# A change to a kernel

A Trainium2 kernel in raw Bass. Each change is traced through the code before it is run; then its result is given, and at the end why.

## The inputs

The reference program's inputs, by name, type and shape:

~~~text
L0_attn_x: float32 [32, 256, 128]
L0_attn_Wq: float32 [128, 128]
L0_attn_bq: float32 [128]
L0_attn_Wk: float32 [128, 128]
L0_attn_bk: float32 [128]
L0_attn_Wv: float32 [128, 128]
L0_attn_bv: float32 [128]
L0_attn_Wo: float32 [128, 128]
L0_attn_bo: float32 [128]
L0_attn_prior_lambda: float32 []
L0_ffn_gate_w: float32 [12, 128]
L0_ffn_expert_bias: float32 [12]
L0_ffn_w1: float32 [8, 256, 128]
L0_ffn_w2: float32 [8, 128, 256]
~~~

## The kernel

This version passes the check below. Parts that the changes do not touch are left out, as marked.

~~~python
from contextlib import ExitStack
import concourse.bass as bass
from concourse import mybir
F32 = mybir.dt.float32
F32R = mybir.dt.float32r
BF16 = mybir.dt.bfloat16
I32 = mybir.dt.int32
ALU = mybir.AluOpType
ACT = mybir.ActivationFunctionType
AX = mybir.AxisListType
P = 128
def wait(eng, sem, value):
    if not (isinstance(value, int) and value <= 0):
        eng.wait_ge(sem, value)
def alone(eng, waits_met):
    eng.sem_inc(waits_met, 1)
def bc(ap, axis, n):
    ap = ap.unsqueeze(axis)
    shape = list(ap.shape)
    shape[axis] = n
    return ap.broadcast_to(shape)
def build(nc, x, wq, bq, wk, bk, wv, bv, wo, bo, lam, gate, ebias, w1, w2, ident, tri, prior, out, reach):
    N, D = x.shape
    E = gate.shape[1]
    FE = w1.shape[1] // 256
    L = prior.shape[0]
    H, HD = 16, 8
    TILES = N // P
    NBATCH = N // L
    G, J = 4, 4
    KT = L // P
    QSCALE = float(HD) ** -0.5
    EPS = 1e-5
    LOWEST = -3.0e38
    SEG = ((0, 8), (8, 8), (16, 16), (32, 16), (48, 16), (0, 16), (16, 16), (32, 16), (48, 8), (56, 8))
    NSEG = len(SEG)
    HALF = 5
    TS = max(n for _, n in SEG)
    GS = 256
    groups = [(2 * n * P + FE * (GS - 1)) // GS for _, n in SEG]
    NG = max(groups)
    SLOTS = NG * GS
    FAR = float(8 * SLOTS)
    MAGIC = float(2 ** 23)
    WE = 1024
    RX, RY = 6, 4
    def through(counts):
        total = [0]
        for c in counts:
            total.append(total[-1] + c)
        return total
# ... lines 52 to 54 left out
    PHASES = {2: (2, 4), 10: (3, 5), 18: (4, 6), 20: (5, None), 26: (6, 7), 30: (7, 8), NBATCH: (8, None)}
    ADDS = {-1: (0, 2, 8), 0: (1, 0, 4), 1: (1, 4, 8), 3: (2, 0, 4), 4: (2, 4, 8), 5: (2, 8, 12), 6: (2, 12, 16),
# ... lines 57 to 59 left out
    def landed(q):
        return sum(32 * SEG[i][1] for i in range(q % 2, q + 1, 2))
    assert D == P and FE * 256 == w1.shape[1] and KT == 2 and G * J == H and E == 12 and FE == 8
    sizes = sorted(set(groups))
    xg_all = {(n, i): nc.dram_tensor(f"xg{n}_{i}", (n * GS, 2 * D), BF16).ap() for n in sizes for i in range(2)}
    yg_all = {(n, i): nc.dram_tensor(f"yg{n}_{i}", (n * GS + 16, D), F32).ap() for n in sizes for i in range(2)}
    xg = [xg_all[n, q % 2] for q, n in enumerate(groups)]
    yg = [yg_all[n, q % 2] for q, n in enumerate(groups)]
    with ExitStack() as ctx:
        def sb(name, shape, dt=F32):
            return ctx.enter_context(nc.sbuf_tensor(name, shape, dt))
        def sem(name):
            return ctx.enter_context(nc.semaphore(name))
# ... lines 73 to 76 left out
        y_back = big[:].rearrange("p (t c d) -> p t c d", c=2, d=D)
        probs = sb("probs", [P, 2, J, 2 * L])
        w_all = sb("w_all", [P, FE * WE], BF16)
        gate_t = sb("gate_t", [P, E])
# ... lines 81 to 153 left out
        lam_b = sb("lam_b", [P, 1])
        prior_f = sb("prior_f", [P, KT, L])
        prior_hi = sb("prior_hi", [P, KT, L], F32R)
        prior_lo = sb("prior_lo", [P, KT, L], F32R)
# ... lines 158 to 163 left out
        a_xt_lo = sb("a_xt_lo", [P, L], BF16)
        q_op = sb("q_op", [P, 2, G, L], BF16)
        k_op = sb("k_op", [P, 2, G, L], BF16)
        q_sel = sb("q_sel", [P, 2, 2 * L], BF16)
# ... lines 168 to 176 left out
        o_lo = sb("o_lo", [P, L], BF16)
        o_b = sb("o_b", [P, KT, D])
        banks = ctx.enter_context(nc.psum_tensor("banks", [P, 8, 512], F32))
        x_in = [sem(f"x_in{s}") for s in range(HALF)]
        consts_in, w1_in, w2_in, gate_in, attn_in = (
            sem("consts_in"), sem("w1_in"), sem("w2_in"), sem("gate_in"), sem("attn_in"))
        zero_in = {k: sem(f"zero_in{k[0]}_{k[1]}") for k in xg_all}
        out_stored = sem("out_stored")
        pool_set, dve_set, pool_split, ffn_ready, tri_ready, attn_ready, attn_pool_ready, bias_turned, bias_ready = (
            sem("pool_set"), sem("dve_set"), sem("pool_split"), sem("ffn_ready"), sem("tri_ready"), sem("attn_ready"),
            sem("attn_pool_ready"), sem("bias_turned"), sem("bias_ready"))
        waits_met = sem("waits_met")
        R = {n: sem(f"r_{n}") for n in (
            "stats_done aggr_done eps_added rstd_done xn_ready xn_turned xtf_ready gate_done hi_done split_done "
            "step gap_ready tanh_ready weights_ready chosen_ready ranked_done ranks_read "
            "owners_ready slots_ready zero_added").split()}
        C = {n: sem(f"c_{n}") for n in (
            "up_done hi_ready lo_ready down_done y_ready").split()}
        scattered = [sem(f"scattered{i}") for i in range(2)]
        cols_in = [sem(f"cols_in{i}") for i in range(RX)]
        y_out = [sem(f"y_out{i}") for i in range(RY)]
        gathered = [sem(f"gathered{t}") for t in range(TS)]
        combined = sem("combined")
        A = {n: sem(f"a_{n}") for n in (
            "stats_done var_ready rstd_ready rstd_step norm_step xn_ready xn_turned xt_hi_ready xt_ready "
            "k_done k_sel_ready k_ready q_done q_sel_ready q_ready v_done v_ready "
            "raw_done max_done max_step cols_ready cols_turned shift_ready "
            "st_done exp_done pv_done ot_ready ot_turned rden_step o_ready "
            "on_turned o_hi_ready o_ready2 proj_done biased x_added").split()}
        def tile_cols(t, n=1):
            return x_all[:, bass.ds(t * D, n * D)]
        block = ctx.enter_context(nc.Block())
        @block.sync
        def _(sp):
            x_tiles = x.rearrange("(n p) d -> p n d", p=P)
            xv = x_all[:].rearrange("p (n d) -> p n d", d=D)
            def load_x(q):
                t0, nt = SEG[q]
                sp.dma_start(xv[:, t0:t0 + nt, :], x_tiles[:, t0:t0 + nt, :]).then_inc(x_in[q], 16)
            load_x(0)
            sp.dma_start(ident_f[:], ident).then_inc(consts_in, 16)
            sp.dma_start(tri_f[:], tri).then_inc(consts_in, 16)
            sp.dma_start(gate_t[:], gate).then_inc(gate_in, 16)
            sp.dma_start(ebias_b[:], ebias.broadcast_to([P, E])).then_inc(gate_in, 16)
            def clear(n, i):
                sp.dma_start(xg_all[n, i].rearrange("(n p) c -> p n c", p=P),
                             bc(zeros[:], 1, 2 * n)).then_inc(zero_in[n, i], 16)
                sp.dma_start(yg_all[n, i][n * GS:n * GS + 16, :], zeros[0:16, :].bitcast(F32)).then_inc(zero_in[n, i], 16)
            load_x(1)
            sp.wait_ge(pool_set, 1)
            clear(sizes[0], 0)
            sp.dma_start(big[:, 0:FE * 256], w1).then_inc(w1_in, 16)
            sp.dma_start(big[:, FE * 256:], w2).then_inc(w2_in, 16)
            clear(sizes[0], 1)
            for n, w in enumerate((wq, wk, wv, wo)):
# ... lines 232 to 236 left out
            sp.dma_start(lam_b[:], lam.broadcast_to([P, 1])).then_inc(attn_in, 16)
            sp.dma_start(prior_f[:], prior.rearrange("(t p) c -> p t c", p=P)).then_inc(attn_in, 16)
            load_x(2)
            clear(sizes[1], 0)
# ... lines 241 to 243 left out
            def load_cols(q, g):
                n = G0[q] + g
                if g == 0:
                    sp.wait_ge(scattered[q % 2], landed(q))
                wait(sp, C["up_done"], n + 1 - RX)
                sp.dma_start_transpose(x_cols[:, n % RX], xg[q][g * GS:(g + 1) * GS, :]).then_inc(cols_in[n % RX], 16)
            def store_y(q, g):
                n = G0[q] + g
                if g == 0 and q >= 2:
                    sp.wait_ge(combined, T0[q - 1])
                wait(sp, C["y_ready"], n + 1)
                rows = yg[q][g * GS:(g + 1) * GS, :]
                sp.dma_start(rows.rearrange("(j p) d -> p j d", p=P), y_rows[:, n % RY]).then_inc(y_out[n % RY], 16)
            def store_out(q):
                t0, nt = SEG[q]
                sp.wait_ge(combined, T0[q + 1])
                sp.dma_start(out_tiles[:, t0:t0 + nt, :], xv[:, t0:t0 + nt, :]).then_inc(out_stored, 16)
            out_tiles = out.rearrange("(n p) d -> p n d", p=P)
            AHEAD = RX + 3
# ... lines 263 to 275 left out
        U, Y, GR, TF = (0, 1), (2, 3), 4, 7
        ST, MX, PV, M = (0, 1), (2, 3), (4, 5), (6, 7)
        RK = 256
        @block.tensor
        def _(pe):
            def turn_tokens(q, k):
                m = K0[q] + k
                wait(pe, R["xn_ready"], m + 1)
                wait(pe, R["xtf_ready"], m)
                for t in range(4):
                    mm = pe.transpose(banks[:, TF, bass.ts(t, P)], xn[:, 4 * k + t, :], ident_f[:])
                mm.then_inc(R["xn_turned"], 1)
            def gate_logits(q, k):
                m = K0[q] + k
                wait(pe, R["xtf_ready"], m + 1)
                if k == 0:
                    wait(pe, R["ranks_read"], q)
                for t in range(4):
                    mm = pe.matmul(banks[:, GR, bass.ts(4 * k + t, E)], xt_f[:, k % 2, bass.ts(t, P)], gate_t[:],
                                   start=True, stop=True)
                mm.then_inc(R["gate_done"], 1)
            def count_ranks(q):
                nt = SEG[q][1]
                wait(pe, R["chosen_ready"], q + 1)
                if q == 0:
                    pe.wait_ge(tri_ready, 1)
                pe.matmul(banks[:, GR, RK:RK + nt * E], tri_h[:], chosen[:, 0:nt * E], start=True, stop=False,
                          skip_group_check=True)
                for k in range(1, nt + 1):
                    mm = pe.matmul(banks[:, GR, RK + k * E:RK + (nt + 1) * E], ones_h[:],
                                   chosen[:, 0:(nt + 1 - k) * E], start=False, stop=k == nt, skip_group_check=True)
                mm.then_inc(R["ranked_done"], 1)
            def route(q):
                nk = SEG[q][1] // 4
                for k in range(nk):
                    turn_tokens(q, k)
                    if k >= 1:
                        gate_logits(q, k - 1)
                gate_logits(q, nk - 1)
                count_ranks(q)
            def load_owner(q, g):
                return pe.value_load(owner[0:1, q % 4, g:g + 1], min_val=0, max_val=(FE - 1) * WE)
            def up(q, g, e):
                n = G0[q] + g
                pe.wait_ge(cols_in[n % RX], 16 * (n // RX + 1))
                wait(pe, C["hi_ready"], n - 1)
                hi, lo = x_cols[:, n % RX, 0, :], x_cols[:, n % RX, 1, :]
                for c in range(2):
                    o = banks[:, U[n % 2], bass.ts(c, GS)]
                    w_hi = w_all[:, bass.ds(e + c * P, P)]
                    w_lo = w_all[:, bass.ds(e + 256 + c * P, P)]
                    pe.matmul(o, w_hi, hi, start=True, stop=False)
                    pe.matmul(o, w_hi, lo, start=False, stop=False)
                    mm = pe.matmul(o, w_lo, hi, start=False, stop=True)
                mm.then_inc(C["up_done"], 1)
            def down(q, g, e):
                n = G0[q] + g
                wait(pe, C["lo_ready"], n + 1)
                wait(pe, C["y_ready"], n - 1)
                for c in range(2):
                    w_hi = w_all[:, bass.ds(e + 512 + c * P, P)]
                    w_lo = w_all[:, bass.ds(e + 768 + c * P, P)]
                    for j in range(2):
                        o = banks[:, Y[n % 2], bass.ts(j, P)]
                        cols = bass.ds(c * GS + j * P, P)
                        pe.matmul(o, h_hi[:, n % 4, cols], w_hi, start=c == 0 and j == 0, stop=False,
                                  skip_group_check=True)
                        pe.matmul(o, h_hi[:, n % 4, cols], w_lo, start=False, stop=False, skip_group_check=True)
                        mm = pe.matmul(o, h_lo[:, n % 4, cols], w_hi, start=False, stop=c == 1, skip_group_check=True)
                mm.then_inc(C["down_done"], 1)
            def experts(q, nxt=None):
                held = {}
                ng = groups[q]
                nk = SEG[nxt][1] // 4 if nxt else 0
                pe.wait_ge(R["owners_ready"], q + 1)
                for g in range(ng + 2):
                    if g < ng:
                        held[g] = load_owner(q, g)
                        up(q, g, held[g])
                    if g >= 2:
                        down(q, g - 2, held.pop(g - 2))
                    if 6 <= g < 6 + nk:
                        turn_tokens(nxt, g - 6)
                    if 7 <= g < 7 + nk:
                        gate_logits(nxt, g - 7)
                    if nk and g == 14:
                        count_ranks(nxt)
            def banks_left(b):
                pe.wait_ge(A["exp_done"], 16 * b)
                pe.wait_ge(A["max_done"], 16 * b + 10 if b < NBATCH else 16 * b)
                pe.wait_ge(A["ot_ready"], 2 * b - 1)
                wait(pe, A["shift_ready"], 2 * b + 1 if b < NBATCH else 2 * b)
                wait(pe, A["biased"], b - 1)
            def banks_back(q, nxt=None):
                pe.wait_ge(C["hi_ready"], G0[q + 1])
                pe.wait_ge(C["y_ready"], G0[q + 1])
                if nxt:
                    pe.wait_ge(R["xtf_ready"], K0[nxt + 1])
                    pe.wait_ge(R["ranks_read"], nxt + 1)
# ... lines 375 to 384 left out
            for which in range(2):
                for g in range(G):
                    mm = pe.matmul(banks[:, M[1], G * which + g:G * which + g + 1],
                                   bias_f[:, which, J * g:J * g + J, :].rearrange("p j c -> p (j c)"),
                                   ident_f[0:1, 0:1], start=True, stop=True)
            mm.then_inc(bias_turned, 1)
            pe.wait_ge(bias_ready, 1)
            def project(o, w_hi, w_lo, g2, done):
                for k in range(2):
                    g = 2 * g2 + k
                    cols = o[:, bass.ts(k, L)]
                    wh = w_hi[:, J * g:J * g + J, :].rearrange("p j c -> p (j c)")
                    wl = w_lo[:, J * g:J * g + J, :].rearrange("p j c -> p (j c)")
                    pe.matmul(cols, wh, a_xt_hi[:], start=True, stop=False)
                    pe.matmul(cols, wh, a_xt_lo[:], start=False, stop=False)
                    mm = pe.matmul(cols, wl, a_xt_hi[:], start=False, stop=True)
                mm.then_inc(done, 1)
            def raw_half(par, v, k):
                gp, qt, j = v // 8, v % 8 // 4, v % 4
                r, g = 32 * j, 2 * gp + k
                return pe.matmul(banks[:, MX[v % 2], bass.ts(k, L)],
                                 q_op[r:r + 32, par, g, bass.ts(qt, P)], k_op[r:r + 32, par, g, :],
                                 start=True, stop=True)
            def score_half(par, u, k):
                gp, kt, j = u // 8, u % 8 // 4, u % 4
                r, g = 32 * j, 2 * gp + k
                return pe.matmul(banks[:, ST[u % 2], bass.ts(k, L)], k_op[r:r + 32, par, g, bass.ts(kt, P)],
                                 q_op[r:r + 32, par, g, :], start=k == 0, stop=True, skip_group_check=True)
            def four_scores(b, par, u, rb, rpar, v):
                if rb is not None:
                    wait(pe, A["q_ready"], 2 * rb + v // 8 + 1)
                    wait(pe, A["k_ready"], 2 * rb + v // 8 + 1)
                if b is not None:
                    wait(pe, A["shift_ready"], 2 * b + u // 8 + 1)
                for k in range(2):
                    for i in range(2):
                        if b is not None:
                            if k == 0:
                                wait(pe, A["exp_done"], 16 * b + u + i - 1)
                            score_half(par, u + i, k)
                        if rb is not None:
                            if k == 0:
                                wait(pe, A["max_done"], 16 * rb + v + i - 1)
                            mm = raw_half(rpar, v + i, k)
                            if k == 1:
                                mm.then_inc(A["raw_done"], 1)
            def add_prior(u):
                kt = u % 8 // 4
                o = banks[:, ST[u % 2], :].rearrange("p (k c) -> p k c", k=2)
                c0, c1 = max(0, kt * P - reach), min(L, kt * P + P + reach)
                pe.matmul(o[:, :, c0:c1], ident_r[:], bc(prior_hi[:, kt, c0:c1], 1, 2),
                          start=False, stop=True, skip_group_check=True)
                mm = pe.matmul(o[:, :, c0:c1], ident_r[:], bc(prior_lo[:, kt, c0:c1], 1, 2),
                               start=False, stop=True, skip_group_check=True)
                mm.then_inc(A["st_done"], 1)
            def weighted(b, par, w):
                gp, kt, k = w // 4, w % 4 // 2, w % 2
                wait(pe, A["exp_done"], 16 * b + 4 * (w // 2) + 4)
                if w == 0:
                    wait(pe, A["v_ready"], b + 1)
                    wait(pe, A["ot_ready"], 2 * b - 1)
                if w == 4:
                    wait(pe, A["ot_ready"], 2 * b)
                for j in range(J):
                    mm = pe.matmul(banks[32 * j:32 * j + 32, PV[gp], bass.ts(k, L)],
                                   v_op[:, par, kt, J * (2 * gp + k) + j, :],
                                   probs[:, w // 2 % 2, j, bass.ts(k, L)],
                                   start=kt == 0 and k == 0, stop=kt == 1, skip_group_check=True)
                mm.then_inc(A["pv_done"], 1)
            def turn_cols(b, par, gp):
                wait(pe, A["cols_ready"], 2 * b + gp + 1)
                o = banks[:, M[1], :].bitcast(BF16)
                for k in range(2):
                    for qt in range(KT):
                        mm = pe.transpose(o[:, bass.ts(2 * k + qt, P)],
                                          max_cols[:, gp, k, qt].rearrange("p j c -> p (j c)"), ident_h[:])
                mm.then_inc(A["cols_turned"], 1)
            def turn(b, par, ahead=True, main=True, behind=True):
                nxt = 1 - par
                for s in range(8):
                    rb, rpar, v = (b, par, 2 * s + 10) if s < 3 else (b + 1, nxt, 2 * s - 6)
                    raws = main if s < 3 else ahead
                    four_scores(b if main else None, par, 2 * s, rb if raws else None, rpar, v)
                    if main:
                        add_prior(2 * s)
                        add_prior(2 * s + 1)
                    if s == 0:
                        if behind:
                            weighted(b - 1, nxt, 6)
                        if ahead:
                            wait(pe, A["xn_ready"], b + 2)
                            wait(pe, A["biased"], b - 1)
                            for t in range(KT):
                                mm = pe.transpose(banks[:, M[0], bass.ts(t, P)], a_xn[:, t, :], ident_f[:])
                            mm.then_inc(A["xn_turned"], 1)
                    if s == 1:
                        if behind:
                            weighted(b - 1, nxt, 7)
                        if ahead:
                            wait(pe, A["shift_ready"], 2 * b + 1)
                            wait(pe, A["xt_ready"], b + 2)
                            project(banks[:, M[1], :], wk_hi, wk_lo, 0, A["k_done"])
                            project(banks[:, M[0], :], wq_hi, wq_lo, 0, A["q_done"])
                    if s == 2:
                        if main:
                            weighted(b, par, 0)
                        if ahead:
                            wait(pe, A["k_ready"], 2 * b + 3)
                            project(banks[:, M[1], :], wk_hi, wk_lo, 1, A["k_done"])
                            wait(pe, A["q_ready"], 2 * b + 3)
                            project(banks[:, M[0], :], wq_hi, wq_lo, 1, A["q_done"])
                    if s == 3:
                        if main:
                            weighted(b, par, 1)
                            if ahead:
                                wait(pe, A["k_ready"], 2 * b + 4)
                            turn_cols(b, par, 1)
                        if ahead:
                            wait(pe, A["q_ready"], 2 * b + 4)
                            for t in range(KT):
                                o = banks[:, M[0], bass.ts(t, P)]
                                pe.matmul(o, a_xt_hi[:, bass.ts(t, P)], wv_hi[:], start=True, stop=False)
                                pe.matmul(o, a_xt_hi[:, bass.ts(t, P)], wv_lo[:], start=False, stop=False)
                                mm = pe.matmul(o, a_xt_lo[:, bass.ts(t, P)], wv_hi[:], start=False, stop=True)
                            mm.then_inc(A["v_done"], 1)
                    if s == 4:
                        if main:
                            weighted(b, par, 2)
                        if behind:
                            wait(pe, A["ot_ready"], 2 * b)
                            wait(pe, A["o_ready2"], b - 1)
                            wait(pe, A["shift_ready"], 2 * b + 2 if main else 2 * b)
                            for qt in range(KT):
                                if qt == 1:
                                    wait(pe, A["v_ready"], b + 2 if ahead else NBATCH)
                                    wait(pe, A["biased"], b - 1)
                                for g in range(G):
                                    mm = pe.transpose(banks[:, M[1 - qt], bass.ts(g, P)],
                                                      ot_sb[:, g, bass.ts(qt, P)], ident_f[:])
                                mm.then_inc(A["ot_turned"], 1)
                    if s == 5:
                        if main:
                            weighted(b, par, 3)
                        if behind:
                            wait(pe, A["o_ready"], 2 * b)
                            for t in range(KT):
                                mm = pe.transpose(banks[:, M[1], bass.ts(t, P)], o_n[:, t, :], ident_f[:])
                            mm.then_inc(A["on_turned"], 1)
                    if s == 6:
                        if main:
                            weighted(b, par, 4)
                        if behind:
                            wait(pe, A["o_ready2"], b)
                            for t in range(KT):
                                o = banks[:, M[0], bass.ts(t, P)]
                                pe.matmul(o, o_hi[:, bass.ts(t, P)], wo_hi[:], start=True, stop=False)
                                pe.matmul(o, o_hi[:, bass.ts(t, P)], wo_lo[:], start=False, stop=False)
                                mm = pe.matmul(o, o_lo[:, bass.ts(t, P)], wo_hi[:], start=False, stop=True)
                            mm.then_inc(A["proj_done"], 1)
                    if s == 7:
                        if ahead:
# ... lines 546 to 548 left out
                            turn_cols(b + 1, nxt, 0)
                        if main:
                            weighted(b, par, 5)
            turn(-1, 1, main=False, behind=False)
            turn(0, 0, behind=False)
            for b in range(1, NBATCH - 1):
# ... lines 555 to 564 left out
            banks_back(q, nxt)
            turn(NBATCH, 0, ahead=False, main=False)
            route(9)
            experts(9)
        @block.scalar
        def _(act):
            def token_cols(q, k):
                m = K0[q] + k
                wait(act, R["xn_turned"], m + 1)
                wait(act, R["gate_done"], m - 1)
                act.activation(xt_f[:, k % 2, :], banks[:, TF, :], ACT.Copy).then_inc(R["xtf_ready"], 1)
            def weigh(q):
                wait(act, R["gap_ready"], q + 1)
                wait(act, R["weights_ready"], q)
                nt = SEG[q][1]
                act.activation(tanh_gap[:, 0:nt], gap[:, 0:nt], ACT.Tanh, scale=0.5).then_inc(R["tanh_ready"], 1)
            def route(q):
                for k in range(SEG[q][1] // 4):
                    token_cols(q, k)
                weigh(q)
            def silu(q, g):
                n = G0[q] + g
                wait(act, C["up_done"], n + 1)
                wait(act, C["lo_ready"], n - 2)
                act.activation(h_f[:, n % 3, :], banks[:, U[n % 2], :], ACT.Silu)
                wait(act, C["down_done"], n - 3)
                act.activation(h_hi[:, n % 4, :], banks[:, U[n % 2], :], ACT.Silu).then_inc(C["hi_ready"], 1)
            def take_y(q, g):
                n = G0[q] + g
                wait(act, C["down_done"], n + 1)
                wait(act, y_out[n % RY], 16 * (n // RY))
                act.activation(y_rows[:, n % RY].rearrange("p j d -> p (j d)"), banks[:, Y[n % 2], 0:GS],
                               ACT.Copy).then_inc(C["y_ready"], 1)
            def experts(q, nxt=None):
                ng = groups[q]
                nk = SEG[nxt][1] // 4 if nxt else 0
                for g in range(ng + 2):
                    if g < ng:
                        silu(q, g)
                    if g >= 2:
                        take_y(q, g - 2)
                    if 6 <= g < 6 + nk:
                        token_cols(nxt, g - 6)
                    if nk and g == 13:
                        weigh(nxt)
            route(0)
            route(1)
            experts(0, 2)
            experts(1, 3)
            act.wait_ge(attn_ready, 1)
            act.wait_ge(bias_ready, 1)
            def low_rows(sel, which, g2):
                for k in range(2):
                    g = 2 * g2 + k
                    i = act.activation(sel[:, g2, bass.ts(k, L)], banks[:, M[which], bass.ts(k, L)], ACT.Identity,
                                       bias=bias_sel[:, which, g:g + 1], scale=neg_lo[:, which:which + 1])
                return i
            def turn(b, par, ahead=True, main=True, behind=True):
                for s in range(8):
                    for u in (2 * s, 2 * s + 1):
                        if main:
                            q = u // 4
                            wait(act, A["st_done"], 16 * b + u + 1)
                            wait(act, A["pv_done"], 8 * b + 2 * q - 2)
                            act.activation(probs[:, q % 2, u % 4, :], banks[:, ST[u % 2], :],
                                           ACT.Exp).then_inc(A["exp_done"], 1)
                    if s == 0 and ahead:
                        wait(act, A["xn_turned"], b + 2)
                        wait(act, A["v_done"], b + 1)
                        act.activation(a_xt_hi[:], banks[:, M[0], 0:L], ACT.Copy).then_inc(A["xt_hi_ready"], 1)
                    if s in (1, 2) and ahead:
                        n = 2 * (b + 1) + s - 1
                        wait(act, A["k_done"], n + 1)
                        wait(act, A["k_ready"], n - 1)
                        low_rows(k_sel, 1, s - 1).then_inc(A["k_sel_ready"], 1)
                        wait(act, A["q_done"], n + 1)
                        wait(act, A["q_ready"], n - 1)
                        low_rows(q_sel, 0, s - 1).then_inc(A["q_sel_ready"], 1)
                    if s == 3 and behind:
                        wait(act, A["pv_done"], 8 * b)
                        wait(act, A["ot_turned"], 2 * b - 2)
                        act.activation(ot_sb[:, 2:4, :].rearrange("p g c -> p (g c)"),
                                       banks[:, PV[1], :], ACT.Copy).then_inc(A["ot_ready"], 1)
                    if s == 5 and behind:
                        wait(act, A["on_turned"], b)
                        wait(act, A["proj_done"], b - 1)
                        act.activation(o_hi[:], banks[:, M[1], 0:L], ACT.Copy).then_inc(A["o_hi_ready"], 1)
                    if s == 6 and main:
                        wait(act, A["pv_done"], 8 * b + 4)
                        wait(act, A["ot_turned"], 2 * b)
                        act.activation(ot_sb[:, 0:2, :].rearrange("p g c -> p (g c)"),
                                       banks[:, PV[0], :], ACT.Copy).then_inc(A["ot_ready"], 1)
            turn(-1, 1, main=False, behind=False)
            turn(0, 0, behind=False)
            for b in range(1, NBATCH - 1):
# ... lines 660 to 663 left out
            experts(*PHASES[NBATCH])
            turn(NBATCH, 0, ahead=False, main=False)
            route(9)
            experts(9)
        @block.gpsimd
        def _(pool):
# ... lines 670 to 675 left out
            pool.iota(first_slot[:], pattern=[[GS, NG]], base=0, channel_multiplier=0,
                      allow_small_or_imprecise_dtypes=True)
            pool.iota(rank[:], pattern=[[-1, E]], base=E, channel_multiplier=0,
                      allow_small_or_imprecise_dtypes=True).then_inc(pool_set, 1)
            pool.memset(neg_half[:], -0.5)
            pool.memset(bias_f[:], 0.0).then_inc(pool_set, 1)
            pool.wait_ge(pool_set, 2)
            pool.memset(bias_f[:, 1, :, 3 * HD:3 * HD + 2], 1.0).then_inc(pool_set, 1)
            def token_root(q):
                pool.wait_ge(R["aggr_done"], q + 1)
                nt = SEG[q][1]
                pool.tensor_scalar(var_eps[:, 0:nt], meanvar[:, 0:nt, 1], EPS, 1.0, ALU.add,
                                   ALU.mult).then_inc(R["eps_added"], 1)
                pool.wait_ge(R["eps_added"], q + 1)
                pool.tensor_tensor(rstd[:, 0:nt], var_eps[:, 0:nt], neg_half[:, 0:nt],
                                   ALU.pow).then_inc(R["rstd_done"], 1)
# ... lines 692 to 704 left out
            def gather_rows(q, t0, t1):
                if t0 == 0:
                    for r in range(RY):
                        pool.wait_ge(y_out[r], 16 * ((G0[q + 1] - r + RY - 1) // RY))
                wait(pool, combined, T0[q] + t1 - TS)
                for t in range(t0, t1):
                    for c in range(2):
                        i = (T0[q] + t) % TS
                        pool.indirect_dma_start(
                            y_back[:, i, c, :], None, yg[q],
                            bass.IndirectOffsetOnAxis(slots[:, q % 4, c, t:t + 1], 0)).then_inc(gathered[i], 16)
            def attention_constants():
                n = [0]
                def done(ins):
                    n[0] += 1
                    ins.then_inc(pool_split, 1)
                    pool.wait_ge(pool_split, n[0])
                def split(hi, lo, src):
                    done(pool.tensor_copy(hi, src))
                    return pool.tensor_tensor(lo, src, hi, ALU.subtract)
                pool.memset(max_cols[:], 0.0)
                pool.memset(v_op[:], 0.0)
# ... lines 727 to 732 left out
                pool.wait_ge(dve_set, 3)
                for src, hi, lo in ((wq_s[:], wq_hi, wq_lo), (wstage[:, 1, :], wk_hi, wk_lo)):
                    s3 = src.rearrange("p (h d) -> p h d", d=HD)
                    for r in range(3):
                        split(hi[:, :, HD * r:HD * r + HD], lo[:, :, HD * r:HD * r + HD], s3)
                split(wv_hi[:], wv_lo[:], wstage[:, 2, :])
                split(wo_hi[:], wo_lo[:], wstage[:, 3, :]).then_inc(attn_pool_ready, 1)
            def root(S, b, n, ve, rs, mv):
                wait(pool, S["var_ready"], b + 1)
                alone(pool, waits_met)
                pool.tensor_scalar(ve[:], mv[:, :, 1], EPS, 1.0, ALU.add, ALU.mult).then_inc(S["rstd_step"], 1)
                wait(pool, S["rstd_step"], b + 1)
                wait(pool, S["xn_ready"], b)
                pool.tensor_tensor(rs[:], ve[:], neg_half[:, 0:n], ALU.pow).then_inc(S["rstd_ready"], 1)
            def norm_apply(S, b, tile0, n, mv, rs, dst):
                wait(pool, S["var_ready"], b + 1)
                wait(pool, S["xn_turned"], b)
                pool.tensor_tensor(dst[:], tile_cols(tile0, n).rearrange("p (t d) -> p t d", d=D),
                                   bc(mv[:, :, 0], 2, D), ALU.subtract).then_inc(S["norm_step"], 1)
                wait(pool, S["norm_step"], b + 1)
                wait(pool, S["rstd_ready"], b + 1)
                pool.tensor_tensor(dst[:], dst[:], bc(rs[:], 2, D), ALU.mult).then_inc(S["xn_ready"], 1)
            def batch_norm(b):
                root(A, b, KT, a_var_eps, a_rstd, a_meanvar)
                norm_apply(A, b, KT * b, KT, a_meanvar, a_rstd, a_xn)
            def scatter_turns(q, b, nb=4):
                for i in range(SEG[q][1] // nb):
                    scatter_rows(q, nb * i, nb * i + nb)
                    if i % 2 == 0:
                        batch_norm(b + 2 + i // 2)
            def gather_turns(q, b, nb=4):
                for i in range(SEG[q][1] // nb):
                    gather_rows(q, nb * i, nb * i + nb)
                    if i % 2 == 0:
                        batch_norm(b + 2 + i // 2)
            def norm_turns(b0, b1):
                for b in range(b0, b1):
                    batch_norm(b + 2)
# ... lines 771 to 810 left out
        def _(dve):
# ... lines 812 to 825 left out
            def link(ins):
                steps[0] += 1
                ins.then_inc(R["step"], 1)
                dve.wait_ge(R["step"], steps[0])
            def token_stats(q, k):
                t0 = SEG[q][0]
                if k == 0 and q < HALF:
                    dve.wait_ge(x_in[q], 16)
                if k == 0 and q >= HALF:
                    dve.wait_ge(A["x_added"], (t0 + SEG[q][1]) // KT)
                for t in range(4 * k, 4 * k + 4):
                    i = dve.bn_stats(stats[:, t, :], tile_cols(t0 + t))
                i.then_inc(R["stats_done"], 1)
            def token_moments(q):
                dve.wait_ge(R["stats_done"], K0[q + 1])
                wait(dve, R["xn_ready"], K0[q])
                for t in range(SEG[q][1]):
                    i = dve.bn_aggr(meanvar[:, t, :], stats[:, t, :])
                i.then_inc(R["aggr_done"], 1)
# ... lines 845 to 860 left out
            def first_choice(q):
                nt = SEG[q][1]
                dve.wait_ge(R["gate_done"], K0[q + 1])
                link(dve.tensor_tensor(logits[:, 0:nt], banks[:, GR, 0:nt * E].rearrange("p (t e) -> p t e", e=E),
                                       bc(ebias_b[:], 1, nt), ALU.add))
                link(dve.tensor_reduce(top0[:, 0:nt], logits[:, 0:nt], AX.X, ALU.max))
                link(dve.tensor_tensor(eq[:, 0:nt], logits[:, 0:nt], bc(top0[:, 0:nt], 2, E), ALU.is_equal))
                link(dve.tensor_tensor(ranked[:, 0:nt], eq[:, 0:nt], bc(rank[:], 1, nt), ALU.mult))
                link(dve.tensor_reduce(first0[:, 0:nt], ranked[:, 0:nt], AX.X, ALU.max))
                link(dve.tensor_tensor(hot0[:, 0:nt], bc(rank[:], 1, nt), bc(first0[:, 0:nt], 2, E), ALU.is_equal))
            def second_choice(q):
                nt = SEG[q][1]
# ... lines 873 to 875 left out
                dve.tensor_tensor(gap[:, 0:nt], top0[:, 0:nt], top1[:, 0:nt], ALU.subtract).then_inc(R["gap_ready"], 1)
                link(dve.tensor_tensor(eq[:, 0:nt], masked[:, 0:nt], bc(top1[:, 0:nt], 2, E), ALU.is_equal))
                link(dve.tensor_tensor(ranked[:, 0:nt], eq[:, 0:nt], bc(rank[:], 1, nt), ALU.mult))
                link(dve.tensor_reduce(first1[:, 0:nt], ranked[:, 0:nt], AX.X, ALU.max))
                link(dve.tensor_tensor(hot1[:, 0:nt], bc(rank[:], 1, nt), bc(first1[:, 0:nt], 2, E), ALU.is_equal))
                wait(dve, R["ranked_done"], q)
                dve.tensor_tensor(chosen[:, 0:nt * E].rearrange("p (t e) -> p t e", e=E), hot0[:, 0:nt], hot1[:, 0:nt],
                                  ALU.add).then_inc(R["chosen_ready"], 1)
            def weights(q):
                nt = SEG[q][1]
                dve.wait_ge(R["tanh_ready"], q + 1)
                dve.tensor_scalar(wts[:, q % 4, 0, 0:nt], tanh_gap[:, 0:nt], 0.25, 0.25, ALU.mult, ALU.add)
                dve.tensor_scalar(wts[:, q % 4, 1, 0:nt], tanh_gap[:, 0:nt], -0.25, 0.25, ALU.mult,
                                  ALU.add).then_inc(R["weights_ready"], 1)
                dve.wait_ge(R["weights_ready"], q + 1)
                dve.scalar_tensor_tensor(z0[:, 0:nt], first0[:, 0:nt], float(E - FE), wts[:, q % 4, 0, 0:nt], ALU.is_le, ALU.mult)
                link(dve.scalar_tensor_tensor(z1[:, 0:nt], first1[:, 0:nt], float(E - FE), wts[:, q % 4, 1, 0:nt],
                                              ALU.is_le, ALU.mult))
                link(dve.tensor_tensor(w_zero[:, 0:nt], z0[:, 0:nt], z1[:, 0:nt], ALU.add))
            def expert_bases(q):
# ... lines 896 to 904 left out
                link(dve.tensor_tensor(ends[:], scan2[:, 4:], scan2[:, 0:FE], ALU.add))
                dve.tensor_tensor(past[:], bc(first_slot[0:1, :], 2, FE), bc(ends[0:1, :], 1, NG), ALU.is_ge)
                link(dve.tensor_tensor(base[:, 0:FE], ends[:], scan0[:, 4:], ALU.subtract))
            def token_slots(q):
# ... lines 909 to 912 left out
                dve.tensor_tensor(slot_e[:, 0:nt], banks[:, GR, RK:RK + nt * E].rearrange("p (t e) -> p t e", e=E),
                                  bc(base[:], 1, nt), ALU.add).then_inc(R["ranks_read"], 1)
                dve.wait_ge(R["ranks_read"], q + 1)
                dve.tensor_tensor(pick0[:, 0:nt], slot_e[:, 0:nt], hot0[:, 0:nt], ALU.mult)
# ... lines 917 to 922 left out
            def add_zero_experts(q, k):
                for t in range(4 * k, 4 * k + 4):
                    xt = tile_cols(SEG[q][0] + t)
                    i = dve.scalar_tensor_tensor(xt, xn[:, t, :], w_zero[:, t:t + 1], xt, ALU.mult, ALU.add)
                i.then_inc(R["zero_added"], 1)
# ... lines 928 to 941 left out
            def combine(q, t):
                n = T0[q] + t
                dve.wait_ge(gathered[n % TS], 32 * (n // TS + 1))
                dve.wait_ge(R["zero_added"], K0[q + 1])
                xt = tile_cols(SEG[q][0] + t)
                link(dve.scalar_tensor_tensor(xt, y_back[:, n % TS, 0, :], wts[:, q % 4, 0, t:t + 1], xt,
                                              ALU.mult, ALU.add))
                dve.scalar_tensor_tensor(xt, y_back[:, n % TS, 1, :], wts[:, q % 4, 1, t:t + 1], xt,
                                         ALU.mult, ALU.add).then_inc(combined, 1)
            def low_part(q, g):
                n = G0[q] + g
                dve.wait_ge(C["hi_ready"], n + 1)
                wait(dve, C["down_done"], n - 3)
                dve.tensor_tensor(h_lo[:, n % 4, :], h_f[:, n % 3, :], h_hi[:, n % 4, :],
                                  ALU.subtract).then_inc(C["lo_ready"], 1)
            def experts(q, nxt=None):
                ng = groups[q]
                nk = SEG[nxt][1] // 4 if nxt else 0
                for g in range(ng):
                    low_part(q, g)
                    if g < nk:
                        token_stats(nxt, g)
                    if nk and g == 4:
                        token_moments(nxt)
                    if 5 <= g < 5 + nk:
                        token_norm(nxt, g - 5)
                    if nk and g == 11:
                        first_choice(nxt)
                    if nk and g == 12:
                        second_choice(nxt)
                    if nk and g == 13:
                        weights(nxt)
                    if nk and g == 14:
                        expert_bases(nxt)
                        token_slots(nxt)
# ... lines 977 to 981 left out
            def done(ins):
                n[0] += 1
                ins.then_inc(dve_set, 1)
                dve.wait_ge(dve_set, n[0])
            wv4 = w_all[:].rearrange("p (e c) -> p e c", c=WE)
            def first_weights():
                dve.wait_ge(w1_in, 16)
                done(dve.tensor_copy(wv4[:, :, 0:256], w1_f))
                dve.tensor_tensor(wv4[:, :, 256:512], w1_f, wv4[:, :, 0:256],
                                  ALU.subtract).then_inc(ffn_ready, 1)
            def second_weights():
                dve.wait_ge(w2_in, 16)
                done(dve.tensor_copy(wv4[:, :, 512:768], w2_f))
                dve.tensor_tensor(wv4[:, :, 768:1024], w2_f, wv4[:, :, 512:768],
                                  ALU.subtract).then_inc(ffn_ready, 1)
                dve.wait_ge(attn_in, 160)
                dve.tensor_scalar(wq_s[:], wstage[:, 0, :], QSCALE, None, ALU.mult).then_inc(dve_set, 1)
                n[0] += 1
            def attention_constants():
# ... lines 1001 to 1006 left out
                iv = ident_f[:].rearrange("p (j c) -> p j c", c=32)
                dve.tensor_reduce(neg_lo[:, 0:1], iv[:, :, HD:2 * HD], AX.XY, ALU.add, negate=True)
                dve.tensor_reduce(neg_lo[:, 1:2], iv[:, :, 2 * HD:3 * HD], AX.XY, ALU.add, negate=True)
                done(dve.tensor_scalar(prior_f[:], prior_f[:], lam_b[:, 0:1], None, ALU.mult))
                done(dve.tensor_copy(prior_hi[:], prior_f[:]))
                dve.tensor_tensor(prior_lo[:], prior_f[:], prior_hi[:].bitcast(F32),
                                  ALU.subtract).then_inc(attn_ready, 1)
            dve.wait_ge(consts_in, 32)
# ... lines 1015 to 1025 left out
            MX, M = (2, 3), (6, 7)
            def batch_stats(b):
                norm_stats(A, b, KT * b, KT, a_stats, a_meanvar)
            def maxima(b, v):
                gp, qt, j = v // 8, v % 8 // 4, v % 4
                wait(dve, A["raw_done"], 16 * b + v + 1)
                wait(dve, A["max_done"], 16 * b + v - 1)
                if v % 8 == 0:
                    wait(dve, A["cols_ready"], 2 * b + gp - 1)
                alone(dve, waits_met)
                for k in range(2):
                    i = dve.tensor_tensor_reduce(dump[:, 2 * (v % 2) + k, :], banks[:, MX[v % 2], bass.ts(k, L)],
                                                 prior_f[:, qt, :], 1.0, LOWEST, ALU.add, ALU.max,
                                                 row_max[:, gp, k, qt, j:j + 1])
                i.then_inc(A["max_done"], 1)
            def columns(b, gp):
                wait(dve, A["max_done"], 16 * b + 8 * gp + 8)
                wait(dve, A["cols_turned"], 2 * b + gp - 1)
                rm = row_max[:, gp].rearrange("p k t j -> p (k t) j")
                mc = max_cols[:, gp].rearrange("p k t j c -> p (k t) j c")
                hi, lo = mc[:, :, :, 3 * HD], mc[:, :, :, 3 * HD + 1]
                dve.tensor_scalar(hi, rm, -1.0, None, ALU.mult).then_inc(A["max_step"], 1)
                wait(dve, A["max_step"], 2 * b + gp + 1)
                dve.scalar_tensor_tensor(lo, rm, -1.0, hi, ALU.mult, ALU.subtract).then_inc(A["cols_ready"], 1)
            def merge(b, par, gp):
                wait(dve, A["cols_turned"], 2 * b + gp + 1)
                wait(dve, A["max_done"], 16 * b + 8 * gp + 8)
                q = q_op[:, par, 2 * gp:2 * gp + 2, :].rearrange("p g c -> p (g c)")
                dve.tensor_tensor(q, banks[:, M[1], :].bitcast(BF16)[:, 0:2 * L], q,
                                  ALU.add).then_inc(A["shift_ready"], 1)
            def operand(kind, dst, sel, b, nxt, g2):
                which = "qk".index(kind)
                wait(dve, A[kind + "_sel_ready"], 2 * (b + 1) + g2 + 1)
                for k in range(2):
                    g = 2 * g2 + k
                    i = dve.scalar_tensor_tensor(dst[:, nxt, g, :], banks[:, M[which], bass.ts(k, L)],
                                                 bias_col[:, which, g:g + 1], sel[:, g2, bass.ts(k, L)],
                                                 ALU.add, ALU.add)
                i.then_inc(A[kind + "_ready"], 1)
            def turn(b, par, ahead=True, main=True, behind=True):
                nxt = 1 - par
                q, t0, t1 = ADDS.get(b, (0, 0, 0))
                for s in range(8):
                    rb, v = (b, 2 * s + 10) if s < 3 else (b + 1, 2 * s - 6)
                    raws = main if s < 3 else ahead
                    if s == 6 and behind:
                        wait(dve, A["o_hi_ready"], b)
                        wait(dve, A["proj_done"], b - 1)
                        dve.tensor_tensor(o_lo[:], banks[:, M[1], 0:L], o_hi[:],
                                          ALU.subtract).then_inc(A["o_ready2"], 1)
                    if raws:
                        maxima(rb, v)
                    if s == 3 and main:
                        merge(b, par, 1)
                    if s == 7 and ahead:
                        merge(b + 1, nxt, 0)
                    if raws:
                        maxima(rb, v + 1)
                    if s == 0 and ahead:
                        wait(dve, A["xt_hi_ready"], b + 2)
                        dve.tensor_tensor(a_xt_lo[:], banks[:, M[0], 0:L], a_xt_hi[:],
# ... lines 1087 to 1099 left out
                    if s == 4 and behind:
                        for qt in range(KT):
                            wait(dve, A["ot_turned"], 2 * (b - 1) + qt + 1)
                            wait(dve, A["on_turned"], b - 1)
                            ov = banks[:, M[1 - qt], :].rearrange("p (h c) -> p h c", c=32)
                            dve.reciprocal(rden[:, qt, :], ov[:, :, HD]).then_inc(A["rden_step"], 1)
                            wait(dve, A["rden_step"], 2 * (b - 1) + qt + 1)
                            dve.tensor_tensor(o_n[:, qt, :].rearrange("p (h d) -> p h d", d=HD), ov[:, :, 0:HD],
                                              bc(rden[:, qt, :], 2, HD), ALU.mult).then_inc(A["o_ready"], 1)
                    if s == 5 and ahead and b + 2 < NBATCH:
                        batch_stats(b + 2)
# ... lines 1111 to 1126 left out
            done(dve.tensor_copy(bias_col[:].rearrange("p w g -> p (w g)"), banks[:, M[1], 0:2 * G]))
            dve.tensor_tensor(bias_sel[:], bias_col[:], bc(neg_lo[:], 2, G), ALU.mult).then_inc(bias_ready, 1)
            combine(0, 0)
            combine(0, 1)
# ... lines 1131 to 1148 left out
def kernel(**inputs):
# ... lines 1150 to 1152 left out
    def f32(name):
        return np.asarray(inputs[name])
    x = f32("L0_attn_x")
    B, L, D = x.shape
    w1, w2 = f32("L0_ffn_w1"), f32("L0_ffn_w2")
    FE, F, _ = w1.shape
# ... lines 1159 to 1180 left out
    args = [nc.dram_tensor(f"in_{k}", v.shape, mybir.dt.from_np(v.dtype), kind="ExternalInput").ap()
            for k, v in arrays.items()]
    out = nc.dram_tensor("out", (B * L, D), F32, kind="ExternalOutput").ap()
# ... lines 1184 to 1188 left out
~~~

## The check

Each version is built for the chip and then run in the instruction-level simulator with its race detector on. The run must end, and the outputs must be finite and agree with the reference within bounds. A version can fail by a data race, a semaphore race, a deadlock, NaN or inf, wrong values, a read of memory that it has not written, or a refusal by the build. The simulator fills memory that was never written with NaN and refuses most reads of bytes that still belong to an earlier tile. The race detector takes semaphore waits and drains, with what follows from them, as order. Queue order serves between TensorE's matmuls and transposes, except in the row-tile case below; on another engine it does not order a compute instruction's write after an earlier compute instruction's read, whatever the distance. It also counts as data races, when nothing orders them, two engines on one PSUM bank and 32-partition quadrant, reads included; two matmuls from different row tiles of one tiling mode into one bank and quadrant; and two Pool instructions in which different Q7 cores both read or both write the same 16 partitions, the cores being counted from each operand's start partition. A wait on an engine's compute instruction covers its earlier compute instructions. Most reads of SBUF or PSUM bytes last written under another tensor's name are refused, padding included.

## Change 1, to the kernel above

~~~diff
--- before.py
+++ after.py
@@ -201,7 +201,7 @@
             "stats_done var_ready rstd_ready rstd_step norm_step xn_ready xn_turned xt_hi_ready xt_ready "
             "k_done k_sel_ready k_ready q_done q_sel_ready q_ready v_done v_ready "
             "raw_done max_done max_step cols_ready cols_turned shift_ready "
-            "st_done exp_done pv_done ot_ready ot_turned rden_step o_ready "
+            "st_done exp_done seed_ready pv_done ot_ready ot_turned rden_step o_ready "
             "on_turned o_hi_ready o_ready2 proj_done biased x_added").split()}
         def tile_cols(t, n=1):
             return x_all[:, bass.ds(t * D, n * D)]
@@ -324,9 +324,9 @@
                     o = banks[:, U[n % 2], bass.ts(c, GS)]
                     w_hi = w_all[:, bass.ds(e + c * P, P)]
                     w_lo = w_all[:, bass.ds(e + 256 + c * P, P)]
-                    pe.matmul(o, w_hi, hi, start=True, stop=False)
-                    pe.matmul(o, w_hi, lo, start=False, stop=False)
-                    mm = pe.matmul(o, w_lo, hi, start=False, stop=True)
+                    pe.matmul(o, w_hi, hi, start=c == 0, stop=False, skip_group_check=True)
+                    pe.matmul(o, w_hi, lo, start=False, stop=False, skip_group_check=True)
+                    mm = pe.matmul(o, w_lo, hi, start=False, stop=True, skip_group_check=True)
                 mm.then_inc(C["up_done"], 1)
             def down(q, g, e):
                 n = G0[q] + g
@@ -409,19 +409,22 @@
                 gp, kt, j = u // 8, u % 8 // 4, u % 4
                 r, g = 32 * j, 2 * gp + k
                 return pe.matmul(banks[:, ST[u % 2], bass.ts(k, L)], k_op[r:r + 32, par, g, bass.ts(kt, P)],
-                                 q_op[r:r + 32, par, g, :], start=k == 0, stop=True, skip_group_check=True)
+                                 q_op[r:r + 32, par, g, :], start=k == 0 and u % 2 == 0, stop=True,
+                                 skip_group_check=True)
             def four_scores(b, par, u, rb, rpar, v):
                 if rb is not None:
                     wait(pe, A["q_ready"], 2 * rb + v // 8 + 1)
                     wait(pe, A["k_ready"], 2 * rb + v // 8 + 1)
                 if b is not None:
                     wait(pe, A["shift_ready"], 2 * b + u // 8 + 1)
+                    wait(pe, A["exp_done"], 16 * b + u)
+                    wait(pe, A["seed_ready"], 8 * b + u // 2 + 1)
                 for k in range(2):
                     for i in range(2):
                         if b is not None:
-                            if k == 0:
-                                wait(pe, A["exp_done"], 16 * b + u + i - 1)
-                            score_half(par, u + i, k)
+                            mm = score_half(par, u + 1 - i, k)
+                            if k == 1 and i == 0:
+                                mm.then_inc(A["st_done"], 1)
                         if rb is not None:
                             if k == 0:
                                 wait(pe, A["max_done"], 16 * rb + v + i - 1)
@@ -467,7 +470,6 @@
                     four_scores(b if main else None, par, 2 * s, rb if raws else None, rpar, v)
                     if main:
                         add_prior(2 * s)
-                        add_prior(2 * s + 1)
                     if s == 0:
                         if behind:
                             weighted(b - 1, nxt, 6)
@@ -619,15 +621,24 @@
                     i = act.activation(sel[:, g2, bass.ts(k, L)], banks[:, M[which], bass.ts(k, L)], ACT.Identity,
                                        bias=bias_sel[:, which, g:g + 1], scale=neg_lo[:, which:which + 1])
                 return i
+            def seed(b, s):
+                wait(act, A["exp_done"], 16 * b + 2 * s - 1)
+                kt = s % 4 // 2
+                act.activation(banks[:, ST[1], :].rearrange("p (k c) -> p k c", k=2), bc(prior_f[:, kt, :], 1, 2),
+                               ACT.Copy).then_inc(A["seed_ready"], 1)
             def turn(b, par, ahead=True, main=True, behind=True):
                 for s in range(8):
-                    for u in (2 * s, 2 * s + 1):
-                        if main:
-                            q = u // 4
-                            wait(act, A["st_done"], 16 * b + u + 1)
-                            wait(act, A["pv_done"], 8 * b + 2 * q - 2)
-                            act.activation(probs[:, q % 2, u % 4, :], banks[:, ST[u % 2], :],
+                    if main and s == 0:
+                        seed(b, 0)
+                    if main:
+                        q = s // 2
+                        wait(act, A["pv_done"], 8 * b + 2 * q - 2)
+                        for i in (1, 0):
+                            wait(act, A["st_done"], 16 * b + 2 * s + 2 - i)
+                            act.activation(probs[:, q % 2, 2 * (s % 2) + i, :], banks[:, ST[i], :],
                                            ACT.Exp).then_inc(A["exp_done"], 1)
+                        if s < 7:
+                            seed(b, s + 1)
                     if s == 0 and ahead:
                         wait(act, A["xn_turned"], b + 2)
                         wait(act, A["v_done"], b + 1)
~~~

### Trace

1. The diff, hunk by hunk.
 - The semaphore `a_seed_ready` is added.
 - `up`: the three matmuls into `banks[:, U[n%2], c]` use `start=c == 0` and skip the group check (banks 0 and 1).
 - `score_half`: `start` holds only for k==0 and even u, so bank ST[1]=1 never gets a start.
 - `four_scores`: PE waits `exp_done` 16b+u and `seed_ready` 8b+u//2+1. It issues the odd score first and increments `st_done` on its k==1 half.
 - `turn` on PE: `add_prior(2 * s + 1)` goes.
 - ACT: `seed(b, s)` writes `prior_f` into bank 1. The exps run odd then even, and the next seed follows.

2. `up`. A start clears the written bits of the whole 2 KiB bank over the written quadrants, as the Trainium skill's PSUM page says. For c=0 the first matmul clears bank U[n%2] and sets columns 0..255 on 128 partitions; the next two add. For c=1 the bits of 256..511 are clear, so `w_hi, hi` overwrites and the next two add. The values equal the old ones. Afterwards all 512 columns carry set bits, whereas the old second start left 0..255 clear.

3. Do the bits of bank 1 hold when the scores arrive? Odd u uses start=False, so an element adds only where its bit is set. Bank 1 is used only as U[1] and ST[1]; MX/Y are 2,3, GR is 4, PV is 4,5 and M/TF are 6,7. Even scores start in bank 0 and clear only that bank. Each `experts` run has 15 or 23 groups, so odd n occurs and its last `up` leaves bank 1 fully set. ACT runs `experts(0, 2)` and `experts(1, 3)` before `turn(0)`. PE's matching calls are partly left out (375 to 384), but the `up_done` counts demand them. ACT writes do not alter bits. The score k=0 half adds onto seeded columns 0..255, and k=1 onto 256..511.

4. Seed content. For u=2s+1, kt = (2s+1)%8//4: s=0 gives 0, s=2 gives 1, s=5 gives 0, s=7 gives 1. `s % 4 // 2` gives 0,1,0,1. The orientation is that of `prior_hi[:, kt, ...]`, and both k halves get it, as in the old broadcast. `prior_f` equals hi+lo up to rounding. The seed spans all 256 columns rather than the reach window, and the maxima also use full `prior_f`. It is scaled under `done(...)` before the instruction that raises `attn_ready`, which ACT awaits before its first turn. The shapes [P,2,256] agree on both sides. The output is fp32 in PSUM, which ScalarE may write, and it fits one bank.

5. Can the seed collide with a read or write of bank 1? `seed(b, s+1)` waits `exp_done` 16b+2s+1. The exps of pair s raise it to 16b+2s+1 (odd) and 16b+2s+2 (even), so the odd exp's read is complete. That exp waited `st_done` 16b+2s+1, so the PE writes are complete too. `seed(b, 0)` waits 16b-1, the odd exp of pair 7 of batch b-1: 15 for b=1, which matches.

6. For b=0 that wait is skipped. Is ACT's own silu read of bank 1 then unordered against the seed's write? `take_y` for the last group waits `down_done` n+1. `down` waits `lo_ready` n+1, and `low_part` waits `hi_ready` n+1, raised by the second Silu. The chain returns to ACT, so all silu reads and `up` writes are covered. The same chain serves every experts phase between turns. A following `up` is held by `banks_left` with `exp_done` 16b, and no seed is outstanding because s=7 issues none.

7. Does the PE start on the right seed? Seeds per batch are one plus seven, making eight. The first pair waits 8b+1, s=4 waits 8b+5 and s=7 waits 8b+8; these match ACT's order. Both exps of pair s-1 are done by `exp_done` 16b+2s, so bank 0 is free as well.

8. `st_done`. In `four_scores` the order is (odd,k0), (even,k0), (odd,k1) with the increment, (even,k1), then `add_prior(2s)` with the increment. The values are 16b+2s+1 and 16b+2s+2. ACT waits `2 * s + 2 - i`: +1 for odd and +2 for even. Matmuls complete in program order per the Trainium skill's TensorE page, so +1 covers both odd halves and +2 covers bank 0 with its prior. `mm` is reassigned by `raw_half` only after the increment is attached. While ACT reads bank 1, PE is in banks 0, 2 and 3.

9. Row tiles. In one pair, bank 1 receives only row tile j of u+1 for both k, and of the score matmuls bank 0 receives only that of u. The next pair's different row tiles sit behind the exps. The raw halves keep their banks and `max_done` waits.

10. Probs. Slot `2 * (s % 2) + i` with q=s//2 equals u%4 and u//4: s=5, i=1 gives q=2, slot 3 (u=11). The `pv_done` wait keeps the value 8b+2q-2. `weighted` waits for multiples of four exps, which are whole pairs, so the odd-first order hides nothing.

11. Does the stricter PE wait make a cycle? PE step s needs exps s-1 and seed s; ACT issues both before the other work of step s-1. Those exps need ACT's other work of step s-2, whose waits name PE products of step s-2 or earlier: `k_done` at s=1,2, `pv_done` 8b at s=3 (PE s=1), `on_turned` at s=5, and `ot_turned` 2b at s=6 (PE s=4). At s=2 ACT also needs `k_ready` 2b+2 − 1 + 2 = 2b+3 for the first operand. It is raised by DVE, whose call is left out, while PE itself waits for that value in step 2. The exps' own `pv_done` at s=4 needs 8b+2, raised by weighted 0 and 1 in PE steps 2 and 3. At s=6 it needs 8b+4, from steps 4 and 5. At s=0 it needs 8b-2, from steps 6 and 7 of the previous turn. No cycle appears. At a batch boundary ACT seeds right after its turn or experts call, which PE needs in the same order.

12. Step 11's arithmetic, cleaned: for s=2, n=2(b+1)+1, so `k_ready` n-1 is 2b+2, the previous batch's last operand, which is even easier to meet.

13. Other ends. One more semaphore keeps the total near 120, and no SBUF is added. Accumulation with `start=False` after `stop=True` already occurs in the even bank, and `last_mm` has no effect. All writers of `exp_done` and `seed_ready` are ACT in order, so no wait is ambiguous.

14. Weighing. No fault is found. The riskiest access is the odd score matmul adding onto an ACT-written bank, which depends on set bits. It is closed by `start=c == 0` in `up`, which leaves all 512 columns set, and by the `seed_ready` wait. What remains is the left-out parts of `turn` and the phase calls. The forecast is a pass.

Verdict before the run: it passes the check (chance of passing: 88 in 100).

### Result

The version passed the check. It also gave the right result on a Trainium2 chip.

## Why change 1 passed

A near version failed with a data race:

~~~text
PsumBankConflict: PSUM bank conflict (core 0): DVE READ(banks) and the earlier PE WRITE(banks) both use PSUM bank 2, partitions 0-31, and nothing orders them: the earlier instruction is PE instruction #726 and engine DVE is only synchronized with PE instructions through #725.
Prior Instruction I-3451 :  PE Matmult out=[dt.float32@banks_set+1280:[[4096, 128], [1, 256]]] in=[dt.bfloat16@k_op_set+256:[[2048, 32], [1, 256]], dt.bfloat16@q_op_set+256:[[2048, 32], [1, 128]]] start_tensor_calc=True stop_tensor_calc=True tile_size=(32, 128) tile_position=(0, 0)  update:S[a_raw_done]++1
[cut]
~~~

From that version to this one:

~~~diff
--- before.py
+++ after.py
@@ -421,8 +421,8 @@
                     wait(pe, A["seed_ready"], 8 * b + u // 2 + 1)
                 for k in range(2):
-                    for i in (1, 0):
+                    for i in range(2):
                         if b is not None:
-                            mm = score_half(par, u + i, k)
-                            if k == 1 and i == 1:
+                            mm = score_half(par, u + 1 - i, k)
+                            if k == 1 and i == 0:
                                 mm.then_inc(A["st_done"], 1)
                         if rb is not None:
~~~

The easiest place to break was the shared loop in `four_scores`. The scores go odd first, so that ACT can read seeded bank 1 first. The raw halves in the same loop body must stay in ascending order. DVE's `maxima(b, v)` waits `raw_done` 16b+v+1, so the first increment must belong to v.

`for i in range(2)` with `score_half(par, u + 1 - i, k)` reverses only the scores, while `raw_half(rpar, v + i, k)` still finishes v before v+1.

The near version's `for i in (1, 0)` reversed both. Its first `raw_done` increment came from v+1, so the wait for v was met before v's k=1 half. The message fits: the unordered PE write starts at offset 1280, which is bank 2 plus 256, the k=1 half of `MX[0]`. It is #726, while DVE is synchronised only through #725. The operands at 256 with tile position (0, 0) point to v=0. The reader is likely the `tensor_tensor_reduce` in `maxima`. The rule against unordered use of one bank and quadrant is in the check and the message; the Trainium skill's PSUM page calls such a collision a hardware error.

The seed itself holds because the last odd `up`, with `start=c == 0`, leaves all 512 columns of bank 1 set, and `seed_ready` orders ACT's write before the adds.

The trace in hindsight. The forecast was right. Steps 2, 3, 5 and 8 decided it: written bits, the seed's order and odd-first `st_done`. The raw side was hardly tested: step 9 says the raw halves "keep their banks and `max_done` waits" and never matches `raw_done` to v, the pairing that the near version broke.

Step 1 is false in saying that the three matmuls of `up` use `start=c == 0`: only the first does, and the other two keep `start=False`, as step 2 assumes.

Step 8 is false in "PE is in banks 0, 2 and 3": after `add_prior`, PE may also write banks 4 and 5 in `weighted`, and 6 and 7 in the projections, while ACT reads bank 1. None of these is bank 1.

Step 11 is false in "2b+2 − 1 + 2 = 2b+3": n is 2b+3, so the wait is 2b+2, as step 12 says.

Step 3 leaned on left-out PE calls. The pass and the separate chip run settle the doubts about set bits and cycles for this program.

To carry over. When a change reverses the issue order of one group of matmuls in a loop shared with another, check for each group that the nth semaphore increment still belongs to the item whose reader waits for n.
